# A change to a kernel

A Trainium2 kernel in raw Bass. Each change is traced through the code before it is run; then its result is given, and at the end why.

## The inputs

The reference program's inputs, by name, type and shape:

~~~text
L0_attn_hidden_states: float32 [2, 1024, 512]
L0_attn_Wq: float32 [4096, 512]
L0_attn_Wk: float32 [1024, 512]
L0_attn_Wv: float32 [1024, 512]
L0_attn_Wo: float32 [512, 4096]
L0_ffn_Wq: float32 [64, 512]
L0_ffn_Wr: float32 [48, 64]
L0_ffn_aux_keys: float32 [128, 64]
L0_ffn_aux_values: float32 [128, 512]
L0_ffn_Wvd: float32 [32, 512]
L0_ffn_Wvu: float32 [512, 32]
L0_ffn_Wu1: float32 [128, 512]
L0_ffn_bu1: float32 [128]
L0_ffn_Wu2: float32 [1, 128]
L0_ffn_bu2: float32 [1]
L0_ffn_gate_w1: float32 []
L0_ffn_gate_bias: float32 []
L0_ffn_log_rel: float32 [128]
L1_attn_Wq: float32 [512, 512]
L1_attn_Wk: float32 [512, 128]
L1_attn_Wv: float32 [512, 128]
L1_attn_Wo: float32 [512, 512]
L1_ffn_W: float32 [512, 512]
L1_ffn_bias: float32 [512]
L1_ffn_A: float32 [16, 16, 512]
L1_ffn_Bf: float32 [16, 512, 16]
L1_ffn_coeffs: float32 [16]
L1_ffn_scales: float32 [16]
~~~

## The kernel

This version passes the check below. Parts that the changes do not touch are left out, as marked.

~~~python
from contextlib import ExitStack
import numpy as np
import concourse.bass as bass
from concourse import mybir
F = mybir.dt.float32
R = mybir.dt.float32r
BF = mybir.dt.bfloat16
ALU = mybir.AluOpType
ACT = mybir.ActivationFunctionType
AX = mybir.AxisListType
P = 128
B, S, E = 2, 1024, 512
NT = S // P
EC = E // P
H0, KV0, D0 = 32, 8, 128
GQ = H0 // KV0
KV1, D1 = 8, 16
# ... lines 18 to 26 left out
ST1 = 4 * D1 + 2
ONE = 1
V1W = 32
def build(nc, a, out):
    ctx = ExitStack()
    with ctx:
        def sbuf(stack, name, shape, dt=F):
            return stack.enter_context(nc.sbuf_tensor(name, shape, dt))
        def sem(name):
            return ctx.enter_context(nc.semaphore(name))
        ident = sbuf(ctx, "ident", [P, P])
        ident_r = sbuf(ctx, "ident_r", [P, P], R)
        ident_b = sbuf(ctx, "ident_b", [P, P], BF)
        mask_ge = sbuf(ctx, "mask_ge", [P, P], BF)
        mask_le = sbuf(ctx, "mask_le", [P, P], BF)
# ... lines 42 to 55 left out
        psum = ctx.enter_context(nc.psum_tensor("psum", [P, 8, 512], F))
# ... lines 57 to 94 left out
        with phb:
# ... lines 96 to 110 left out
            k_f = sbuf(phb, "k_f", [P, S])
            w_st = sbuf(phb, "w_st", [P, 2, 512])
            wq_hi = sbuf(phb, "wq_hi", [P, 2, 512], R)
            wq_lo = sbuf(phb, "wq_lo", [P, 2, 512], R)
            wk_hi = sbuf(phb, "wk_hi", [P, 512], R)
            wk_lo = sbuf(phb, "wk_lo", [P, 512], R)
            wv_hi = sbuf(phb, "wv_hi", [P, 512], R)
            wv_lo = sbuf(phb, "wv_lo", [P, 512], R)
            wo_hi = sbuf(phb, "wo_hi", [P, 2, 512], R)
            wo_lo = sbuf(phb, "wo_lo", [P, 2, 512], R)
            stat = sbuf(phb, "stat", [P, 3, 4])
        phd = ExitStack()
        with phd:
            q1 = sbuf(phd, "q1", [P, NT, E])
            k1 = sbuf(phd, "k1", [P, NT, KV1 * D1])
            v1 = sbuf(phd, "v1", [P, NT, KV1, D1 + 1])
            g1 = sbuf(phd, "g1", [P, NT, E])
            bias_b = sbuf(phd, "bias_b", [P, E])
            phc = ExitStack()
            with phc:
                gx = sbuf(phc, "gx", [P, NT, E])
                w1_f = sbuf(phc, "w1_f", [P, EC, W1N + E])
                w1_hi = sbuf(phc, "w1_hi", [P, EC, W1N + E], R)
                w1_lo = sbuf(phc, "w1_lo", [P, EC, W1N + E], R)
                st1 = sbuf(phc, "st1", [P, NT, 6])
                mv1 = sbuf(phc, "mv1", [P, NT, 2])
                rs1 = sbuf(phc, "rs1", [P, NT])
                ra = sbuf(phc, "ra", [P, QK1])
# ... lines 139 to 155 stand in the diff
            "x_loaded", "wa_loaded", "wa_hi_done", "wa_lo_done", "xn_ready", "xT_psum", "xT_hi_done", "xT_lo_done",
            "z_psum", "gelu_in", "gelu_exp", "query_psum", "query_done", "router_psum", "sc_done", "gate_in",
            "gate_exp", "att_in", "att_exp", "att_ready", "eT_psum", "eT_done", "aux_psum", "g0_lin", "g0_exp",
            "g0_ready", "g0_stored",
            "tabs_loaded", "w_loaded0", "w_loaded1", "w_hi_done", "w_ready", "prep_psum", "raw_ready", "swapped", "roped",
            "prep_hi", "prep_done", "v_psum", "v_evac", "scores_ready", "negmax_ready", "exp_done", "recip_ready",
            "ta_full", "tb_full", "ta_evac", "tb_evac", "pv_done", "o_norm", "o_hi_done", "o_lo_done",
# ... lines 163 to 169 stand in the diff
            "sync": ("y_stored0", "y_stored1",),
            "vector": ("y_ready", "xT_lo_done", "tb_evac", "o_norm", "oproj_evac", "qm_max", "pv1_evac", "roped", "qkv_evac", "ffn_lin", "g0_lin",),
            "scalar": ("raw_ready", "exp_done", "ta_evac", "qt_evac", "km_exp", "ctxT_evac", "o_hi_done", "v_evac",),
            "gpsimd": ("w_ready",),
            "tensor": ("pv_done", "scores_ready", "tb_full", "oproj_psum", "qt_psum", "km_psum", "qm_psum", "pv1_psum",),
# ... lines 175 to 178 left out
        def hilo(pe, dst, lhs, rhs, start=True, stop=True):
            (lh, ll), (rh, rl) = lhs, rhs
            pe.matmul(dst, ll, rh, start=start, stop=False)
            pe.matmul(dst, lh, rl, start=False, stop=False)
            return pe.matmul(dst, lh, rh, start=False, stop=stop)
# ... lines 184 to 186 left out
        def w_items(prefetch):
            return [(t, *W_STEP[t]) for t in sorted(W_STEP)
                    if prefetch or t in (1, 5, 7, 9, 30, 31)]
        def w_index(prefetch, kind, j):
            return [x[1:] for x in w_items(prefetch)].index((kind, j)) + 1
        def prep_steps(prefetch):
            own = [(j + 1, 8 * j + 2, 8 * j + 4) for j in range(GQ - 1)]
            return own + ([(4, 24, 25), (5, 27, 28)] if prefetch else [])
# ... lines 195 to 198 left out
        def pv_parts(t):
            c = (t - 6) // 4
            return (c, (t - 6) % 4) if t >= 6 else None
# ... lines 202 to 207 stand in the diff
            give_credit(sp, "sync")
            x_view = a["x"].rearrange("(t p) e -> p t e", p=P)
# ... lines 210 to 217 left out
            for dst, src in pro:
                sp.dma_start(dst, src).then_inc(s["pro_loaded"], 16)
# ... lines 220 to 225 left out
            with sp.Fori(0, B) as b:
# ... lines 227 to 239 left out
                def load_unit(kind, j, g, slot, busy_until):
                    src = w_src[kind]
# ... lines 242 to 244 left out
                    sp.dma_start(w_st[:, slot, :], src[n, :, :]).then_inc(s[f"w_loaded{slot}"], 16)
# ... lines 246 to 270 left out
                sp.dma_start(q1[:], xb).then_inc(s["xx_loaded"], 16)
# ... lines 272 to 274 left out
                sp.wait_ge(s["ffn_done"], NT * (b + 1))
                sp.dma_start(wo1[:], a["wo1"]).then_inc(s["wo1_loaded"], 16)
# ... lines 277 to 284 left out
        def _(pool):
# ... lines 286 to 292 left out
            for m in (ident, ident_b):
                pool.affine_select(out=m[:], in_=m[:], compare_op=ALU.not_equal, fill=1.0, base=0,
                                   pattern=[[-1, P]], channel_multiplier=1)
            pool.affine_select(out=mask_ge[:], in_=mask_ge[:], compare_op=ALU.is_ge, fill=NEG, base=0,
                               pattern=[[1, P]], channel_multiplier=-1)
            pool.affine_select(out=mask_le[:], in_=mask_le[:], compare_op=ALU.is_ge, fill=NEG, base=0,
# ... lines 299 to 306 left out
            with pool.Fori(0, B) as b:
                G0 = b * KV0
                def split_lo(u, kind, j):
# ... lines 310 to 312 left out
                    pool.tensor_tensor(lo, w_st[:, slot, :], hi.bitcast(F), ALU.subtract).then_inc(s["w_ready"], 1)
                for i, (kind, j) in enumerate(W_PRE):
                    split_lo((10 * G0 + i, i), kind, j)
                def group(G, prefetch):
                    for i, (t, kind, j) in enumerate(w_items(prefetch)):
                        split_lo((10 * G + 4 + i, i), kind, j)
                with pool.Fori(0, KV0 - 1) as g:
                    group(G0 + g, True)
# ... lines 321 to 326 stand in the diff
            bank = lambda i: psum[:, i, :]
            pe.wait_ge(s["consts"], 2)
# ... lines 329 to 346 left out
            with pe.Fori(0, B) as b:
                G0 = b * KV0
                pe.wait_ge(s["y_ready"], ONE + NT * b)
                def transposed(t, src, base):
                    pe.wait_ge(s["xn_ready"], base + t + 1)
                    pe.wait_ge(s["xT_lo_done"], ONE + base + max(t - 1, 0))
                    for c in range(EC):
                        last = pe.matmul(bank(t % 2)[:, c * P:(c + 1) * P], src[:, t, c * P:(c + 1) * P], ident[:],
# ... lines 355 to 397 left out
                def group(G, prefetch):
# ... lines 399 to 407 left out
                    def scores(t):
# ... lines 409 to 412 left out
                        sl = 2 * (t % 2)
# ... lines 414 to 416 left out
                        for bi, (lo, n) in enumerate(((0, 512), (512, KEYS - 512))):
                            dst = psum[:, sl + bi, 0:n]
# ... lines 419 to 425 left out
                    def transposes(t):
                        qi = t % NT
                        sl = t % 3
# ... lines 429 to 431 left out
                        for kb in range(NT):
                            if kb == qi:
                                src = stat[:, 2, t % 4:t % 4 + 1].broadcast_to([P, P])
                            else:
                                c = (kb - qi - 1) % NT
                                src = probs[:, sl, c * P:(c + 1) * P]
# ... lines 438 to 442 left out
                    def pv(c, part):
# ... lines 444 to 451 left out
                        for i in (2 * part, 2 * part + 1):
                            kb = pv_keys(c)[i]
# ... lines 454 to 461 left out
                    def oproj(pair, tt, dst):
                        first = 4 * pair + (3 if tt < 4 else 4)
                        if tt % 4 == 0:
                            pe.wait_ge(s["o_lo_done"], CG * G + first)
                            if tt == 0:
                                for i in (0, 1):
                                    pe.wait_ge(s["w_ready"], ONE + wbase + w_index(prefetch, "o", 2 * pair + i))
# ... lines 469 to 472 left out
                    for t in range(TG):
# ... lines 474 to 497 left out
                        if t in preps:
                            pr, half = preps[t]
# ... lines 500 to 523 left out
                for i, p in enumerate(("k", "q")):
                    pe.wait_ge(s["w_ready"], ONE + 10 * G0 + i + 1)
                    for half in range(2):
                        pe.wait_ge(s["raw_ready"], ONE + 10 * G0 + 2 * i + half)
                        prep_lump(None, half, w_slot(p, 0))
                with pe.Fori(0, KV0 - 1) as g:
# ... lines 530 to 532 left out
                for t in range(NT + 1):
                    if t < NT:
                        transposed(t, gx, 2 * NT * b + NT)
                    if t >= 1:
# ... lines 537 to 540 left out
                        if u >= 2:
                            pe.wait_ge(s["qkv_evac"], ONE + NT * b + u - 1)
                            pe.wait_ge(s["ffn_lin"], ONE + NT * b + u - 1)
# ... lines 544 to 546 left out
                                            (w1_hi[:, c, lo:lo + n], w1_lo[:, c, lo:lo + n]), c == 0, c == EC - 1)
                        last.then_inc(s["qkv_psum"], 1)
                        for c in range(EC):
# ... lines 550 to 615 stand in the diff
                    if t < NT:
                        pe.wait_ge(s["ctxT_evac"], ONE + NT * b + max(t - 1, 0))
                        for c in range(EC):
                            last = pe.matmul(psum[:, t % 2, c * P:(c + 1) * P], ctx1[:, t, c * P:(c + 1) * P], ident[:],
                                             start=True, stop=True, is_transpose=True)
                        last.then_inc(s["ctxT_psum"], 1)
                    if t >= 1:
# ... lines 623 to 625 left out
                        for c in range(EC):
                            last = pe.matmul(bank(2 + u % 2), ctxT[:, c, u * P:(u + 1) * P], wo1[:, c, :],
# ... lines 628 to 630 left out
        def _(act):
            give_credit(act, "scalar")
            act.wait_ge(s["consts"], 2)
            act.activation(ident_r[:], ident[:], ACT.Copy)
            act.wait_ge(s["pro_stats"], 3)
            act.activation(pr_sm[:, 7 * B * NT:7 * B * NT + 1], pr_sm[:, 0:1], ACT.Copy).then_inc(s["pro_act"], 1)
            act.activation(pr_sm[:, 7 * B * NT + 1:7 * B * NT + 2], pr_sm[:, 0:1], ACT.Copy).then_inc(s["pro_act"], 1)
# ... lines 638 to 640 left out
            with act.Fori(0, B) as b:
                G0 = b * KV0
                def hi_of(t, base):
                    act.wait_ge(s["xT_psum"], base + t + 1)
                    act.activation(xT_hi[:, :, t * P:(t + 1) * P], psum[:, t % 2, :].rearrange("p (c n) -> p c n", c=EC),
                                   ACT.Copy).then_inc(s["xT_hi_done"], 1)
                act.wait_ge(s["wa_loaded"], 16 * (b + 1))
                act.activation(wa_hi[:], wa_f[:], ACT.Copy).then_inc(s["wa_hi_done"], 1)
# ... lines 649 to 661 left out
                act.activation(sc[:], rep[:], ACT.Exp).then_inc(s["att_exp"], 1)
                act.wait_ge(s["eT_psum"], b + 1)
                act.activation(eT[:].rearrange("p t n -> p (t n)"),
                               psum[:, 2:4, :].rearrange("p a n -> p (a n)"), ACT.Copy).then_inc(s["eT_done"], 1)
# ... lines 666 to 670 left out
                def w_hi(idx, i, kind, j):
                    act.wait_ge(s[f"w_loaded{i % 2}"], 16 * (idx + 1))
                    act.activation(w_slot(kind, j)[0], w_st[:, i % 2, :], ACT.Copy).then_inc(s["w_hi_done"], 1)
                def raw_copy(p, half):
                    act.wait_ge(s["prep_psum"], 2 * p + half + 1)
# ... lines 676 to 679 left out
                def q_hi(p, j, free):
                    act.wait_ge(s["roped"], ONE + p + 1)
                    act.wait_ge(s["scores_ready"], ONE + free)
                    act.activation(qT_hi[:, j % 2, :], q_f[:], ACT.Copy).then_inc(s["prep_hi"], 1)
# ... lines 684 to 689 left out
                def group(G, prefetch):
# ... lines 691 to 709 left out
                    def o_hi(c):
                        j, half = c // 2, c % 2
                        act.wait_ge(s["o_norm"], ONE + CG * G + c + 1)
                        act.wait_ge(s["oproj_psum"], ONE + 2 * NT * G + (0 if j < 2 else 4 + 4 * half))
                        act.activation(oT_hi[:, j % 2, 512 * half:512 * half + 512], o_f[:], ACT.Copy)\
                            .then_inc(s["o_hi_done"], 1)
                    for t in range(TG):
                        exp(t)
                        if t == 1:
                            for half in range(2):
                                act.wait_ge(s["v_psum"], 2 * G + half + 1)
# ... lines 721 to 725 left out
                        if t in raws:
                            pr, half = raws[t]
# ... lines 728 to 750 left out
                    if prefetch:
# ... lines 752 to 756 left out
                for p in range(2):
                    for half in range(2):
                        raw_copy(5 * G0 + p, half)
                k_hi(G0)
                q_hi(5 * G0 + 1, 0, TG * G0)
                with act.Fori(0, KV0 - 1) as g:
# ... lines 763 to 765 left out
                act.activation(w1_hi[:], w1_f[:], ACT.Copy).then_inc(s["w1_hi_done"], 1)
                for t in range(NT + 1):
                    if t < NT:
                        hi_of(t, 2 * NT * b + NT)
                    if t >= 1:
# ... lines 771 to 818 stand in the diff
                                   ACT.Copy).then_inc(s["ctxT_evac"], 1)
        @block.vector
        def _(dve):
            give_credit(dve, "vector")
            N2 = B * NT
            def sm(i, n=N2):
# ... lines 825 to 832 left out
            dve.tensor_scalar(sm(0), mv0[:, :, 1], LN_EPS, None, ALU.add).then_inc(s["pro_stats"], 1)
            dve.memset(sm(6, 2), 0.0)
            dve.wait_ge(s["pro_loaded"], 16 * 16)
            dve.tensor_tensor(pr_mix[:], pr_cs[:, :, 0], pr_cs[:, :, 1], ALU.mult)
            dve.drain()
            for k in range(2):
                last = dve.tensor_scalar(pr_b[:, k, :], pr_b[:, k, :], pr_mix[:, k:k + 1], None, ALU.mult)
                last.then_inc(s["pro_stats"], 1)
            dve.wait_ge(s["pro_pow"], 1)
            dve.tensor_tensor(sm(2), rstd0[:], rstd0[:], ALU.mult)
            dve.drain()
            dve.tensor_tensor(sm(1), sm(2), mv0[:, :, 1], ALU.mult).then_inc(s["pro_stats"], 1)
# ... lines 845 to 864 left out
            with dve.Fori(0, B) as b:
                G0 = b * KV0
                def lo_of(t, base):
                    dve.wait_ge(s["xT_hi_done"], base + t + 1)
                    dve.tensor_tensor(xT_lo[:, :, t * P:(t + 1) * P], psum[:, t % 2, :].rearrange("p (c n) -> p c n", c=EC),
                                      xT_hi[:, :, t * P:(t + 1) * P].bitcast(F), ALU.subtract).then_inc(s["xT_lo_done"], 1)
                dve.wait_ge(s["x_loaded"], 16 * (b + 1))
                dve.wait_ge(s["wa_hi_done"], b + 1)
                dve.tensor_tensor(wa_lo[:], wa_f[:], wa_hi[:].bitcast(F), ALU.subtract).then_inc(s["wa_lo_done"], 1)
# ... lines 874 to 878 left out
                for t in range(NT):
                    dve.tensor_scalar(xn[:, t, :], acc[:, t, :], mean[:, t:t + 1], rstd[:, t:t + 1],
                                      ALU.subtract, ALU.mult).then_inc(s["xn_ready"], 1)
# ... lines 882 to 893 left out
                dve.tensor_tensor(zt[:], zt[:], zb[:], ALU.mult).then_inc(s["gelu_in"], 1)
# ... lines 895 to 908 left out
                dve.tensor_scalar(sig, sig, 0.5, scal_b[:, 0:1], ALU.mult, ALU.add).then_inc(s["gate_in"], 1)
# ... lines 910 to 920 left out
                dve.tensor_scalar(u, u, scal_b[:, 1:2], scal_b[:, 2:3], ALU.mult, ALU.add).then_inc(s["gate_in"], 1)
# ... lines 922 to 948 left out
                dve.tensor_reduce(ssum, sc[:], AX.X, ALU.add).then_inc(s["att_ready"], 1)
# ... lines 950 to 954 left out
                for t in range(NT):
                    dve.wait_ge(s["aux_psum"], NT * b + t + 1)
                    dve.scalar_tensor_tensor(xn[:, t, :], psum[:, 4 + t % 2, :], coef[:, t:t + 1], xn[:, t, :],
                                             ALU.mult, ALU.add).then_inc(s["g0_lin"], 1)
# ... lines 959 to 966 left out
                def rope(p, dst):
# ... lines 968 to 970 left out
                    dve.tensor_tensor(swp[:], swp[:], sinT[:], ALU.mult).then_inc(s["rope_mul"], 1)
                    dve.wait_ge(s["rope_mul"], p + 1)
                    dve.tensor_tensor(dst[:], dst[:], swp[:], ALU.add).then_inc(s["roped"], 1)
# ... lines 974 to 982 left out
                def group(G, prefetch):
# ... lines 984 to 992 left out
                    def recip(t):
                        dve.wait_ge(s["exp_done"], ONE + TG * G + t + 1)
                        dve.reciprocal(stat[:, 2, t % 4:t % 4 + 1], stat[:, 1, t % 4:t % 4 + 1]).then_inc(s["recip_ready"], 1)
# ... lines 996 to 1009 left out
                    def o_lo(c):
                        j, half = c // 2, c % 2
                        dve.wait_ge(s["o_hi_done"], ONE + CG * G + c + 1)
                        sl = (slice(None), j % 2, slice(512 * half, 512 * half + 512))
                        dve.tensor_tensor(oT_lo[sl], o_f[:], oT_hi[sl].bitcast(F), ALU.subtract).then_inc(s["o_lo_done"], 1)
                    def add_out(pair, tt):
                        dve.wait_ge(s["acc_zero"], b + 1)
                        dve.wait_ge(s["oproj_psum"], ONE + 2 * NT * G + NT * pair + tt + 1)
# ... lines 1018 to 1074 left out
                dve.tensor_tensor(w1_lo[:], w1_f[:], w1_hi[:].bitcast(F), ALU.subtract).then_inc(s["w1_lo_done"], 1)
                dve.memset(v1[:, :, :, D1:D1 + 1], 1.0)
                dve.wait_ge(s["x1_rstd"], b + 1)
                def qkv_out(u):
                    dve.wait_ge(s["qkv_psum"], NT * b + u + 1)
                    dve.wait_ge(s["qkv_evac"], ONE + NT * b + u)
                    both = psum[:, 2 + 2 * (u % 2):4 + 2 * (u % 2), :].rearrange("p a n -> p (a n)")
                    nh = QK1 // D1
                    qk = both[:, 0:QK1].rearrange("p (h k d) -> p h k d", k=2, d=D1 // 2)
                    tab = lambda lo, n: cs1[:, u, lo:lo + n].unsqueeze(1).broadcast_to([P, nh, n])
                    rbv = rb[:].rearrange("p (h k d) -> p h k d", k=2, d=D1 // 2)
                    dve.tensor_tensor(ra[:].rearrange("p (h d) -> p h d", d=D1),
                                      both[:, 0:QK1].rearrange("p (h d) -> p h d", d=D1), tab(0, D1), ALU.mult)
                    dve.tensor_tensor(rbv[:, :, 0, :], qk[:, :, 1, :], tab(D1, D1 // 2), ALU.mult)
                    dve.tensor_tensor(rbv[:, :, 1, :], qk[:, :, 0, :], tab(D1 + D1 // 2, D1 // 2), ALU.mult)
                    dve.tensor_copy(v1[:, u, :, 0:D1], both[:, QK1:W1N].rearrange("p (g d) -> p g d", d=D1))
                    dve.drain()
                    dve.tensor_tensor(q1[:, u, :], ra[:, 0:E], rb[:, 0:E], ALU.add)
                    dve.tensor_tensor(k1[:, u, :], ra[:, E:QK1], rb[:, E:QK1], ALU.add).then_inc(s["qkv_evac"], 1)
                    dve.wait_ge(s["ffn_psum"], NT * b + u + 1)
                    dve.tensor_tensor(g_lin[:, u % 2, :], psum[:, 6 + u % 2, :], bias_b[:], ALU.add).then_inc(s["ffn_lin"], 1)
                def silu(u):
                    dve.wait_ge(s["ffn_exp"], NT * b + u + 1)
                    dve.scalar_tensor_tensor(g1[:, u, :], g_exp[:, u % 2, :], 1.0, g_lin[:, u % 2, :],
                                             ALU.add, ALU.mult).then_inc(s["ffn_done"], 1)
                for t in range(NT + 2):
                    if t < NT:
                        dve.tensor_scalar(gx[:, t, :], acc[:, t, :], mv1[:, t, 0:1], rs1[:, t:t + 1],
                                          ALU.subtract, ALU.mult).then_inc(s["xn_ready"], 1)
                        lo_of(t, 2 * NT * b + NT)
                    if 1 <= t <= NT:
                        qkv_out(t - 1)
# ... lines 1107 to 1154 stand in the diff
                        dve.wait_ge(s[f"y_stored{t % 2}"], ONE + 8 * NT * b + 16 * (t // 2))
                    dve.scalar_tensor_tensor(y_sb[:, t % 2, :], psum[:, 2 + t % 2, :], 0.5, g1[:, t, :],
                                             ALU.mult, ALU.mult)
                    dve.drain()
                    dve.tensor_tensor(y_sb[:, t % 2, :], y_sb[:, t % 2, :], acc[:, t, :], ALU.add).then_inc(s["y_ready"], 1)
def tables():
    t = np.arange(S, dtype=np.float32)
# ... lines 1162 to 1166 left out
    inv1 = (np.float32(1.0) / np.float32(500000.0) ** (np.arange(0, D1, 2, dtype=np.float32) / np.float32(D1))).astype(np.float32)
    f1 = (t[:, None] * inv1[None, :]).astype(np.float32).astype(np.float64)
    r1 = float(D1) ** -0.25
    cs1 = np.concatenate([np.cos(f1), np.cos(f1), -np.sin(f1), np.sin(f1)], 1) * r1
    cs1 = cs1.reshape(NT, P, 2 * D1).transpose(1, 0, 2)
    return {k: np.ascontiguousarray(v, dtype=np.float32) for k, v in (("cosT", cosT), ("sinT", sinT), ("cs1", cs1))}
def padded(w, rows, cols):
    o = np.zeros((rows, cols), np.float32)
# ... lines 1175 to 1219 left out
~~~

## The check

Each version is built for the chip and then run in the instruction-level simulator with its race detector on. The run must end, and the outputs must be finite and agree with the reference within bounds. A version can fail by a data race, a semaphore race, a deadlock, NaN or inf, wrong values, a read of memory that it has not written, or a refusal by the build. The simulator fills memory that was never written with NaN and refuses most reads of bytes that still belong to an earlier tile.

## Change 1, to the kernel above

~~~diff
--- before.py
+++ after.py
@@ -139,17 +139,19 @@
                 rb = sbuf(phc, "rb", [P, QK1])
                 g_lin = sbuf(phc, "g_lin", [P, 2, E])
                 g_exp = sbuf(phc, "g_exp", [P, 2, E])
-            q_st = sbuf(phd, "q_st", [P, 2, NT, ST1], R)
+            q_st = sbuf(phd, "q_st", [P, 2, NT, GQ, ST1], R)
             k_st = sbuf(phd, "k_st", [P, NT, ST1], R)
-            kT1 = sbuf(phd, "kT1", [P, S], R)
-            qTa = sbuf(phd, "qTa", [P, S], R)
+            kT1 = sbuf(phd, "kT1", [P, 2, S], R)
+            qTa = sbuf(phd, "qTa", [P, 2, S], R)
             qTb = sbuf(phd, "qTb", [P, 2, S], R)
             nm1 = sbuf(phd, "nm1", [P, 2, NT])
             rc1 = sbuf(phd, "rc1", [P, NT])
-            pT1 = sbuf(phd, "pT1", [P, 2, NT * (NT + 1) // 2, P])
             ctx1 = sbuf(phd, "ctx1", [P, NT, E])
+            wo1 = sbuf(phd, "wo1", [P, EC, E])
+            php = ExitStack()
+            with php:
+                pT1 = sbuf(php, "pT1", [P, 2, NT * (NT + 1) // 2, P])
             ctxT = sbuf(phd, "ctxT", [P, EC, S])
-            wo1 = sbuf(phd, "wo1", [P, EC, E])
             y_sb = sbuf(phd, "y_sb", [P, 2, E])
         s = {n: sem(n) for n in (
             "consts", "pro_loaded", "pro_x", "pro_mm", "pro_evac", "pro_act", "pro_stats", "pro_pow", "pro_weff",
@@ -163,7 +165,7 @@
             "oproj_psum", "oproj_evac", "acc_zero", "pt_zero", "rope_mul",
             "gx_loaded", "x1_ready", "x1_stats", "x1_rstd", "w1_loaded", "w1_hi_done", "w1_lo_done", "qkv_psum",
             "qkv_evac", "ffn_psum", "ffn_lin", "ffn_exp", "ffn_done", "xx_loaded", "x1_mul",
-            "wo1_loaded", "st_hi", "st_ready", "qt_psum", "qt_evac", "kt_evac", "qm_psum", "qm_max", "nm_ready",
+            "wo1_loaded", "st_ready", "qt_psum", "qt_evac", "qm_psum", "qm_max", "nm_ready",
             "km_psum", "km_exp", "pv1_psum", "pv1_evac", "ctxT_psum", "ctxT_evac", "y_psum", "y_ready", "y_stored0", "y_stored1",
         )}
         credited = {
@@ -202,6 +204,14 @@
         def pv_keys(c):
             own = 4 * (c % 2)
             return [(own + 4) % 8 + i for i in range(4)] + [own + i for i in range(4)]
+        PH, XL, XP = 2 * GQ, 8, 4 * 2 * GQ + 4
+        NPAIR = KV1 // 2
+        QCH = NT + NT // 2
+        def x_at(j, what):
+            n = XL + 4 * j + 2 * (j > 1) + 2 * (j > 1 + GQ)
+            return n + {"T1": 0, "K": 2, "T2": 4 if j % GQ == 1 else 2}[what]
+        def q_chunks():
+            return [(i, bi, min(512, (i + 1) * P - 512 * bi)) for i in reversed(range(NT)) for bi in range((i + 4) // 4)]
         block = ctx.enter_context(nc.Block())
         @block.sync
         def _(sp):
@@ -321,6 +331,34 @@
                 group(G0 + KV0 - 1, False)
                 pool.wait_ge(s["x1_stats"], b + 1)
                 pool.tensor_tensor(rs1[:], rs1[:], minus_half[:], ALU.pow).then_inc(s["x1_rstd"], 1)
+                pool.wait_ge(s["qkv_evac"], ONE + NT * (b + 1))
+                pool.wait_ge(s["ffn_done"], NT * (b + 1))
+                def stacks(g, par):
+                    k_src = k1[:].rearrange("p t (g d) -> p t g d", d=D1)[:, :, g, :]
+                    q_src = q1[:].rearrange("p t (g j d) -> p t g j d", j=GQ, d=D1)[:, :, g, :, :]
+                    for o in (0, 1):
+                        pool.tensor_copy(k_st[:, :, o * D1:(o + 1) * D1], k_src)
+                    for o in (0, 2):
+                        pool.tensor_copy(q_st[:, par, :, :, o * D1:(o + 1) * D1], q_src)
+                    pool.memset(k_st[:, :, 4 * D1:ST1].bitcast(F), 1.0)
+                    pool.memset(q_st[:, par, :, :, 4 * D1:ST1].bitcast(F), 0.0)
+                    pool.drain()
+                    for o in (2, 3):
+                        last = pool.tensor_tensor(k_st[:, :, o * D1:(o + 1) * D1], k_src, k_st[:, :, 0:D1].bitcast(F),
+                                                  ALU.subtract)
+                    last.then_inc(s["st_ready"], 1)
+                    for o in (1, 3):
+                        last = pool.tensor_tensor(q_st[:, par, :, :, o * D1:(o + 1) * D1], q_src,
+                                                  q_st[:, par, :, :, 0:D1].bitcast(F), ALU.subtract)
+                    last.then_inc(s["st_ready"], 1)
+                for par in range(2):
+                    if par == 1:
+                        pool.wait_ge(s["qt_psum"], ONE + XP * NPAIR * b + 2)
+                    stacks(par, par)
+                with pool.Fori(0, NPAIR - 1) as n:
+                    for par in range(2):
+                        pool.wait_ge(s["qt_psum"], ONE + XP * (NPAIR * b + n) + x_at(GQ * par + 2, "T2") + 2)
+                        stacks(2 * n + 2 + par, par)
         @block.tensor
         def _(pe):
             give_credit(pe, "tensor")
@@ -550,66 +588,94 @@
                             last = hilo(pe, bank(6 + u % 2), xT(c, u * P, (u + 1) * P),
                                         (w1_hi[:, c, W1N:], w1_lo[:, c, W1N:]), c == 0, c == EC - 1)
                         last.then_inc(s["ffn_psum"], 1)
-                X, QM, KM, Y = 0, 2, 4, 6
-                def stack_T(src, evac_count):
-                    pe.wait_ge(s["qt_evac"], ONE + evac_count)
-                    for t in range(NT):
-                        last = pe.matmul(psum[0:ST1, X + t // 4, (t % 4) * P:(t % 4 + 1) * P].bitcast(R), src[:, t, :],
+                QM, KM, X, Y = 0, 2, 6, 7
+                def stack_T(src, half, x):
+                    pe.wait_ge(s["qt_evac"], ONE + x)
+                    for i in range(4):
+                        last = pe.matmul(psum[0:ST1, X, i * P:(i + 1) * P].bitcast(R), src[:, 4 * half + i, :],
                                          ident_r[:], start=True, stop=True, is_transpose=True)
                     last.then_inc(s["qt_psum"], 1)
-                with pe.Fori(0, KV1) as g:
-                    G = b * KV1 + g
-                    pe.wait_ge(s["qkv_evac"], ONE + NT * (b + 1))
-                    pe.wait_ge(s["ffn_lin"], ONE + NT * (b + 1))
-                    pe.wait_ge(s["st_ready"], 5 * G + 1)
-                    stack_T(k_st, 8 * G)
-                    for step in range(GQ + 2):
-                        ha, hb, hc = step, step - 1, step - 2
-                        if ha < GQ:
-                            pe.wait_ge(s["st_ready"], 5 * G + 2 + ha)
-                            if ha == 0:
-                                pe.wait_ge(s["kt_evac"], G + 1)
-                            stack_T(q_st[:, ha % 2], 8 * G + 2 * ha)
-                            pe.wait_ge(s["qt_evac"], ONE + 8 * G + 2 * ha + 1)
-                        if 0 <= hb < GQ:
-                            pe.wait_ge(s["qt_evac"], ONE + 8 * G + 2 * hb + 2)
-                        for i in range(NT):
-                            if ha < GQ:
-                                n = (i + 1) * P
-                                pe.wait_ge(s["qm_max"], ONE + NT * (GQ * G + ha) + i)
-                                for bi in range((n + 511) // 512):
-                                    w = min(512, n - 512 * bi)
-                                    diag = 512 * bi + w == n
-                                    last = pe.matmul(psum[:, QM + bi, 0:w], qTa[0:ST1, i * P:(i + 1) * P],
-                                                     kT1[0:ST1, 512 * bi:512 * bi + w], start=True, stop=not diag)
-                                    if diag:
-                                        last = pe.matmul(psum[:, QM + bi, w - P:w], ident_b[:], mask_le[:],
-                                                         start=False, stop=True)
-                                last.then_inc(s["qm_psum"], 1)
-                            if 0 <= hb < GQ:
-                                n = S - i * P
-                                pe.wait_ge(s["km_exp"], ONE + NT * (GQ * G + hb) + i)
-                                for bi in range((n + 511) // 512):
-                                    w = min(512, n - 512 * bi)
-                                    q0 = i * P + 512 * bi
-                                    last = pe.matmul(psum[:, KM + bi, 0:w], kT1[0:ST1, i * P:(i + 1) * P],
-                                                     qTb[0:ST1, hb % 2, q0:q0 + w], start=True, stop=bi > 0)
-                                    if bi == 0:
-                                        last = pe.matmul(psum[:, KM, 0:P], ident_b[:], mask_ge[:], start=False, stop=True)
-                                last.then_inc(s["km_psum"], 1)
-                            if 0 <= hc < GQ:
-                                if i == 0:
-                                    pe.wait_ge(s["km_exp"], ONE + NT * (GQ * G + hc + 1))
-                                    pe.wait_ge(s["pv1_evac"], ONE + GQ * G + hc)
-                                for kb in range(i + 1):
-                                    off = kb * NT - kb * (kb - 1) // 2 + (i - kb)
-                                    last = pe.matmul(psum[:, Y, i * V1W:i * V1W + D1 + 1], pT1[:, hc % 2, off, :],
-                                                     v1[:, kb, g, :], start=(kb == 0), stop=(kb == i))
-                        if 0 <= hc < GQ:
-                            last.then_inc(s["pv1_psum"], 1)
-                        if ha < GQ:
-                            pe.wait_ge(s["nm_ready"], GQ * G + ha + 1)
-                            stack_T(q_st[:, ha % 2], 8 * G + 2 * ha + 1)
+                def q_scores(j, h, c):
+                    i, bi, w = q_chunks()[c]
+                    pe.wait_ge(s["qm_max"], ONE + QCH * h + (c - 1 if c >= 2 else 0))
+                    diag = 512 * bi + w == (i + 1) * P
+                    last = pe.matmul(psum[:, QM + c % 2, 0:w], qTa[0:ST1, j % 2, i * P:(i + 1) * P],
+                                     kT1[0:ST1, (j // GQ) % 2, 512 * bi:512 * bi + w], start=True, stop=not diag)
+                    if diag:
+                        last = pe.matmul(psum[:, QM + c % 2, w - P:w], ident_b[:], mask_le[:], start=False, stop=True)
+                    last.then_inc(s["qm_psum"], 1)
+                def k_scores(j, h, i):
+                    n = S - i * P
+                    pe.wait_ge(s["km_exp"], ONE + NT * h + (i - 1 if i >= 2 else 0))
+                    sl = KM + 2 * (i % 2)
+                    for bi in range((n + 511) // 512):
+                        w = min(512, n - 512 * bi)
+                        q0 = i * P + 512 * bi
+                        last = pe.matmul(psum[:, sl + bi, 0:w], kT1[0:ST1, (j // GQ) % 2, i * P:(i + 1) * P],
+                                         qTb[0:ST1, j % 2, q0:q0 + w], start=True, stop=bi > 0)
+                        if bi == 0:
+                            last = pe.matmul(psum[:, sl, 0:P], ident_b[:], mask_ge[:], start=False, stop=True)
+                    last.then_inc(s["km_psum"], 1)
+                def pv1(j, h, g, i):
+                    pe.wait_ge(s["km_exp"], ONE + NT * h + i + 1)
+                    if i == 0:
+                        pe.wait_ge(s["pv1_evac"], ONE + h)
+                    for kb in range(i + 1):
+                        off = kb * NT - kb * (kb - 1) // 2 + (i - kb)
+                        last = pe.matmul(psum[:, Y, i * V1W:i * V1W + D1 + 1], pT1[:, j % 2, off, :],
+                                         v1[:, kb, g, :], start=(kb == 0), stop=(kb == i))
+                    if i == NT - 1:
+                        last.then_inc(s["pv1_psum"], 1)
+                def pair(N, n, prefetch):
+                    for j in range(PH):
+                        h = PH * N + j
+                        one, two = prefetch or j + 1 < PH, prefetch or j + 2 < PH
+                        g = 2 * n + j // GQ
+                        for k in range(NT):
+                            if k > 0:
+                                k_scores(j, h, k)
+                            if one and k < QCH // 2:
+                                q_scores(j + 1, h + 1, 2 * k)
+                                q_scores(j + 1, h + 1, 2 * k + 1)
+                            if k >= 2:
+                                pv1(j, h, g, k - 2)
+                            if two and k in (1, 3):
+                                if k == 1:
+                                    pe.wait_ge(s["st_ready"], 2 * (2 * N + (j + 2) // GQ + 1))
+                                stack_T(q_st[:, ((j + 2) // GQ) % 2, :, (j + 2) % GQ, :], k // 2, XP * N + x_at(j, "T1") + k // 2)
+                            if j % GQ == 1 and (prefetch or j < GQ) and k in (4, 5):
+                                if k == 4:
+                                    pe.wait_ge(s["st_ready"], 2 * (2 * N + j // GQ + 1) + 1)
+                                stack_T(k_st, k - 4, XP * N + x_at(j, "K") + k - 4)
+                            if one and k in (6, 7):
+                                if k == 6:
+                                    pe.wait_ge(s["nm_ready"], h + 2)
+                                stack_T(q_st[:, ((j + 1) // GQ) % 2, :, (j + 1) % GQ, :], k - 6, XP * N + x_at(j, "T2") + k - 6)
+                        pv1(j, h, g, NT - 2)
+                        if one:
+                            pe.wait_ge(s["qt_evac"], ONE + XP * N + x_at(j, "T2") + 2)
+                            k_scores(j + 1, h + 1, 0)
+                        pv1(j, h, g, NT - 1)
+                N0 = NPAIR * b
+                pe.wait_ge(s["qkv_evac"], ONE + NT * (b + 1))
+                pe.wait_ge(s["ffn_lin"], ONE + NT * (b + 1))
+                pe.wait_ge(s["st_ready"], 4 * N0 + 1)
+                for half in range(2):
+                    stack_T(k_st, half, XP * N0 + half)
+                pe.wait_ge(s["st_ready"], 4 * N0 + 2)
+                for j in range(2):
+                    for half in range(2):
+                        stack_T(q_st[:, 0, :, j, :], half, XP * N0 + 2 + 2 * j + half)
+                for c in range(QCH):
+                    q_scores(0, PH * N0, c)
+                pe.wait_ge(s["nm_ready"], PH * N0 + 1)
+                for half in range(2):
+                    stack_T(q_st[:, 0, :, 0, :], half, XP * N0 + 6 + half)
+                pe.wait_ge(s["qt_evac"], ONE + XP * N0 + XL)
+                k_scores(0, PH * N0, 0)
+                with pe.Fori(0, NPAIR - 1) as n:
+                    pair(N0 + n, n, True)
+                pair(N0 + NPAIR - 1, NPAIR - 1, False)
                 pe.wait_ge(s["wo1_loaded"], 16 * (b + 1))
                 pe.wait_ge(s["pv1_evac"], ONE + GQ * KV1 * (b + 1))
                 for t in range(NT + 1):
@@ -771,48 +837,35 @@
                         u = t - 1
                         act.wait_ge(s["ffn_lin"], ONE + NT * b + u + 1)
                         act.activation(g_exp[:, u % 2, :], g_lin[:, u % 2, :], ACT.Tanh, scale=0.5).then_inc(s["ffn_exp"], 1)
-                X, QM, KM, Y = 0, 2, 4, 6
+                QM, KM, X, Y = 0, 2, 6, 7
                 act.wait_ge(s["qkv_evac"], ONE + NT * (b + 1))
                 act.wait_ge(s["ffn_done"], NT * (b + 1))
-                with act.Fori(0, KV1) as g:
-                    G = b * KV1 + g
-                    def stack_evac(dst, n, sm):
-                        act.wait_ge(s["qt_psum"], ONE + n)
-                        act.activation(dst, psum[0:ST1, X:X + 2, :].rearrange("p a n -> p (a n)"), ACT.Copy).then_inc(sm, 1)
-                    def stack_hi(dst, src, order):
-                        for o in order:
-                            last = act.activation(dst[:, :, o * D1:(o + 1) * D1], src, ACT.Copy)
-                        last.then_inc(s["st_hi"], 1)
-                    k_src = k1[:].rearrange("p t (g d) -> p t g d", d=D1)
-                    q_src = q1[:].rearrange("p t (h d) -> p t h d", d=D1)
-                    def q_hi1(j):
-                        act.wait_ge(s["qt_psum"], ONE + 9 * G + (1 + 2 * (j - 1) if j >= 2 else 0))
-                        stack_hi(q_st[:, j % 2], q_src[:, :, GQ * g + j, :], (0, 2))
-                    act.wait_ge(s["qt_psum"], ONE + 9 * G)
-                    stack_hi(k_st, k_src[:, :, g, :], (0, 1))
-                    q_hi1(0)
-                    act.wait_ge(s["km_psum"], ONE + NT * GQ * G)
-                    stack_evac(kT1[0:ST1, :], 9 * G + 1, s["kt_evac"])
-                    for step in range(GQ + 1):
-                        ha, hb = step, step - 1
-                        if ha < GQ:
-                            act.wait_ge(s["qm_psum"], ONE + NT * (GQ * G + ha))
-                            stack_evac(qTa[0:ST1, :], 9 * G + 2 + 2 * ha, s["qt_evac"])
-                            if ha + 1 < GQ:
-                                q_hi1(ha + 1)
-                        if 0 <= hb < GQ:
-                            act.wait_ge(s["pv1_psum"], ONE + GQ * G + max(hb - 1, 0))
-                            for i in range(NT):
-                                n = NT - i
-                                off = i * NT - i * (i - 1) // 2
-                                act.wait_ge(s["km_psum"], ONE + NT * (GQ * G + hb) + i + 1)
-                                act.activation(pT1[:, hb % 2, off:off + n, :].rearrange("p k n -> p (k n)"),
-                                               psum[:, KM:KM + 2, :].rearrange("p a n -> p (a n)")[:, 0:n * P],
-                                               ACT.Exp).then_inc(s["km_exp"], 1)
-                        if ha < GQ:
-                            if ha >= 2:
-                                act.wait_ge(s["km_psum"], ONE + NT * (GQ * G + ha - 1))
-                            stack_evac(qTb[0:ST1, ha % 2, :], 9 * G + 3 + 2 * ha, s["qt_evac"])
+                def stack_evac(dst, half, x):
+                    act.wait_ge(s["qt_psum"], ONE + x + 1)
+                    act.activation(dst[0:ST1, 512 * half:512 * half + 512], psum[0:ST1, X, :], ACT.Copy)\
+                        .then_inc(s["qt_evac"], 1)
+                def pair(N, prefetch):
+                    for j in range(PH):
+                        h = PH * N + j
+                        for i in range(NT):
+                            n = NT - i
+                            off = i * NT - i * (i - 1) // 2
+                            act.wait_ge(s["km_psum"], ONE + NT * h + i + 1)
+                            act.activation(pT1[:, j % 2, off:off + n, :].rearrange("p k n -> p (k n)"),
+                                           psum[:, KM + 2 * (i % 2):KM + 2 * (i % 2) + 2, :]
+                                           .rearrange("p a n -> p (a n)")[:, 0:n * P],
+                                           ACT.Exp).then_inc(s["km_exp"], 1)
+                            if i == 4 and j % GQ == 1 and (prefetch or j < GQ):
+                                stack_evac(kT1[:, (j // GQ + 1) % 2], 0, XP * N + x_at(j, "K"))
+                            if i >= 6 and (prefetch or j + 1 < PH):
+                                stack_evac(qTb[:, (j + 1) % 2], i - 6, XP * N + x_at(j, "T2") + i - 6)
+                N0 = NPAIR * b
+                stack_evac(kT1[:, 0], 0, XP * N0)
+                for half in range(2):
+                    stack_evac(qTb[:, 0], half, XP * N0 + 6 + half)
+                with act.Fori(0, NPAIR - 1) as n:
+                    pair(N0 + n, True)
+                pair(N0 + NPAIR - 1, False)
                 for t in range(NT):
                     act.wait_ge(s["ctxT_psum"], NT * b + t + 1)
                     act.activation(ctxT[:, :, t * P:(t + 1) * P], psum[:, t % 2, :].rearrange("p (c n) -> p c n", c=EC),
@@ -1107,48 +1160,55 @@
                     if t >= 2:
                         silu(t - 2)
                 dve.drain()
-                X, QM, KM, Y = 0, 2, 4, 6
-                dve.memset(k_st[:, :, 4 * D1:ST1].bitcast(F), 1.0)
-                with dve.Fori(0, KV1) as g:
-                    G = b * KV1 + g
-                    k_src = k1[:].rearrange("p t (g d) -> p t g d", d=D1)
-                    q_src = q1[:].rearrange("p t (h d) -> p t h d", d=D1)
-                    def stack_lo(dst, src, order, hi_at, n):
-                        dve.wait_ge(s["st_hi"], n)
-                        for o in order:
-                            last = dve.tensor_tensor(dst[:, :, o * D1:(o + 1) * D1], src,
-                                                     dst[:, :, hi_at * D1:(hi_at + 1) * D1].bitcast(F), ALU.subtract)
-                        return last
-                    def q_lo1(j):
-                        stack_lo(q_st[:, j % 2], q_src[:, :, GQ * g + j, :], (1, 3), 0, 5 * G + 2 + j)
-                        dve.memset(q_st[:, j % 2, :, 4 * D1:ST1].bitcast(F), 0.0).then_inc(s["st_ready"], 1)
-                    stack_lo(k_st, k_src[:, :, g, :], (2, 3), 0, 5 * G + 1).then_inc(s["st_ready"], 1)
-                    q_lo1(0)
-                    for step in range(GQ + 2):
-                        ha, hc = step, step - 2
-                        if ha < GQ:
-                            if ha + 1 < GQ:
-                                q_lo1(ha + 1)
-                            for i in range(NT):
-                                n = (i + 1) * P
-                                dve.wait_ge(s["qm_psum"], ONE + NT * (GQ * G + ha) + i + 1)
-                                dve.tensor_reduce(nm1[:, ha % 2, i:i + 1],
-                                                  psum[:, QM:QM + 2, :].rearrange("p a n -> p (a n)")[:, 0:n],
-                                                  AX.X, ALU.max, negate=True).then_inc(s["qm_max"], 1)
-                            dve.wait_ge(s["qm_max"], ONE + NT * (GQ * G + ha + 1))
-                            dve.wait_ge(s["qt_evac"], ONE + 8 * G + 2 * ha + 1)
-                            dve.tensor_copy(q_st[:, ha % 2, :, 4 * D1], nm1[:, ha % 2, :])
-                            dve.drain()
-                            dve.tensor_tensor(q_st[:, ha % 2, :, 4 * D1 + 1], nm1[:, ha % 2, :],
-                                              q_st[:, ha % 2, :, 4 * D1].bitcast(F), ALU.subtract).then_inc(s["nm_ready"], 1)
-                        if 0 <= hc < GQ:
-                            dve.wait_ge(s["pv1_psum"], ONE + GQ * G + hc + 1)
-                            ov = psum[:, Y, 0:NT * V1W].rearrange("p (t w) -> p t w", w=V1W)
-                            dve.reciprocal(rc1[:], ov[:, :, D1])
-                            dve.drain()
-                            dve.tensor_tensor(ctx1[:].rearrange("p t (h d) -> p t h d", d=D1)[:, :, GQ * g + hc, :],
-                                              ov[:, :, 0:D1], rc1[:].unsqueeze(2).broadcast_to([P, NT, D1]), ALU.mult)\
-                                .then_inc(s["pv1_evac"], 1)
+                QM, KM, X, Y = 0, 2, 6, 7
+                def stack_evac(dst, half, x):
+                    dve.wait_ge(s["qt_psum"], ONE + x + 1)
+                    dve.tensor_copy(dst[0:ST1, 512 * half:512 * half + 512], psum[0:ST1, X, :]).then_inc(s["qt_evac"], 1)
+                def maximum(h, c):
+                    i, bi, w = q_chunks()[c]
+                    dve.wait_ge(s["qm_psum"], ONE + QCH * h + c + 1)
+                    dve.tensor_reduce(nm1[:, bi, i:i + 1], psum[:, QM + c % 2, 0:w], AX.X, ALU.max, negate=True)\
+                        .then_inc(s["qm_max"], 1)
+                def max_rows(j, h):
+                    rows = q_st[:, (j // GQ) % 2, :, j % GQ, 4 * D1:ST1]
+                    dve.drain()
+                    dve.tensor_tensor(nm1[:, 0, 4:NT], nm1[:, 0, 4:NT], nm1[:, 1, 4:NT], ALU.min)
+                    dve.drain()
+                    dve.tensor_copy(rows[:, :, 0], nm1[:, 0, :])
+                    dve.drain()
+                    dve.tensor_tensor(rows[:, :, 1], nm1[:, 0, :], rows[:, :, 0].bitcast(F), ALU.subtract)\
+                        .then_inc(s["nm_ready"], 1)
+                def pair(N, n, prefetch):
+                    for j in range(PH):
+                        h = PH * N + j
+                        one, two = prefetch or j + 1 < PH, prefetch or j + 2 < PH
+                        for c in range(QCH):
+                            if one:
+                                maximum(h + 1, c)
+                            if two and c in (3, 7):
+                                stack_evac(qTa[:, (j + 2) % 2], c // 4, XP * N + x_at(j, "T1") + c // 4)
+                        if one:
+                            max_rows(j + 1, h + 1)
+                        if j % GQ == 1 and (prefetch or j < GQ):
+                            stack_evac(kT1[:, (j // GQ + 1) % 2], 1, XP * N + x_at(j, "K") + 1)
+                        dve.wait_ge(s["pv1_psum"], ONE + h + 1)
+                        ov = psum[:, Y, 0:NT * V1W].rearrange("p (t w) -> p t w", w=V1W)
+                        dve.reciprocal(rc1[:], ov[:, :, D1])
+                        dve.drain()
+                        dve.tensor_tensor(ctx1[:].rearrange("p t (h d) -> p t h d", d=D1)[:, :, PH * n + j, :],
+                                          ov[:, :, 0:D1], rc1[:].unsqueeze(2).broadcast_to([P, NT, D1]), ALU.mult)\
+                            .then_inc(s["pv1_evac"], 1)
+                N0 = NPAIR * b
+                stack_evac(kT1[:, 0], 1, XP * N0 + 1)
+                for j in range(2):
+                    for half in range(2):
+                        stack_evac(qTa[:, j], half, XP * N0 + 2 + 2 * j + half)
+                for c in range(QCH):
+                    maximum(PH * N0, c)
+                max_rows(0, PH * N0)
+                with dve.Fori(0, NPAIR - 1) as n:
+                    pair(N0 + n, n, True)
+                pair(N0 + NPAIR - 1, NPAIR - 1, False)
                 for t in range(NT):
                     dve.wait_ge(s["y_psum"], NT * b + t + 1)
                     if t >= 2:
~~~

### Trace

**1. Hunks in order.**
- Buffers: `q_st` gains a GQ axis. `kT1` and `qTa` gain a 2-slot axis. `wo1` moves ahead of `pT1`. `pT1` sits in `php`, which closes at once, so `ctxT` and `y_sb` reuse its bytes.
- Semaphores: `st_hi` and `kt_evac` are dropped.
- Helpers: `PH=8`, `XL=8`, `XP=36`, `NPAIR=4`, `QCH=12`, `x_at`, `q_chunks`.
- Pool: `stacks` builds hi/lo rows of `k_st` and `q_st`, incrementing `st_ready` twice.
- PE: QM banks 0-1, KM banks 2-5, X bank 6, Y bank 7; `pair` pipelines heads.
- Act: `stack_evac`, exps and `pair`. Vector: maxima, `max_rows`, evacuations, context.

**2. Space and overlays.** `q_st` goes from 4224 to 16896 bytes (+12672); `kT1` and `qTa` add 4096 each, so +20864. The overlay of `ctxT` (16384) and `y_sb` (4096) under `pT1` (36864) saves 20480. Net growth is 384 bytes; the total cannot be formed because lines 42 to 55 are left out.

After `bias_b`, `wo1` now starts at 16896+2112+3·8192+64+32+16384 = 60064 and ends at 68256. If `W1N` is 768 (its line is left out), `phc` places `w1_lo` at 57344 to 77824. Can the `wo1` load overwrite a live `w1_lo`? The load follows `sp.wait_ge(s["ffn_done"], NT * (b + 1))`, and `ffn_done` follows `ffn_psum`, the last matmul that reads `w1_lo`. Closed.

`ctxT` over `pT1`: Act writes `ctxT` after `ctxT_psum`, and PE reaches that only past `pv1_evac` for all heads. Closed within a batch. For `y_sb` against the next batch's `pT1` writes, the ordering on the stores would be in left-out sync lines; not judged.

**3. Pool stacks.** Operands are SBUF only, which suits an engine without PSUM access. `k_src` is [128,8,16] and `q_src` is [128,8,4,16], matching their destinations. The hi copies precede `pool.drain()`, then the lo subtractions read them. The tail rows `4 * D1:ST1` are written by the two memsets before any transpose reads them.

Is a slot overwritten early? Slot 0 serves heads 0-3; head 3's second transpose is issued at j=2, and Pool waits for `x_at(2,"T2")+2`. Slot 1 waits for `x_at(6,"T2")+2`, covering head 7. `k_st` for group 1 is transposed at j=1 and for the next pair at j=5, both before those points. In the prologue, `stacks(1, 1)` waits for two k transposes. No early overwrite.

**4. Maxima and score banks.** `q_chunks` gives two chunks each for rows 7..4 and one for rows 3..0: 12. PE issues 2k and 2k+1 for k<6: 12. Chunk c waits for c-1 maxima, freeing bank c%2; chunks 0 and 1 wait for all 12 of the earlier head. `nm1[:, 1, 4:8]` is written only for rows 4 to 7, which is what the min reads. KM slot i%2 waits for i-1 exps, so exp i-2 has finished. These banks hold.

**5. `pT1` reuse.** The old Act wait on `pv1_psum` is removed. Can exp of head j overwrite slot j%2 while PE still reads it for head j-2? Act waits on `km_psum` of (j,0), which PE issues after `pv1(j-1, NT-2)`, hence after all of head j-2's `pv1`. The Trainium skill's TensorE page says matmuls start and complete in program order, so that increment covers the reads. The removed wait has a substitute.

**6. X-bank counts, ordinary pair.** Every `stack_T` at index x waits `qt_evac >= ONE + x`; its evacuation waits `qt_psum >= ONE + x + 1`. One bank therefore makes each evacuation follow the last, even with Act and Vector both incrementing `qt_evac`. The prologue is k 0-1, head 0 2-3, head 1 4-5, second head 0 6-7: total 8 = `XL`.

By hand in a full pair (base XP·N):
- j=0: T1 8,9; T2 10,11.
- j=1: T1 12,13; K 14,15; T2 16,17.
- j=2: n = 8+8+2 = 18, matching.
- j=5: n = 8+20+2 = 30; T1 30,31; K 32,33; T2 34,35.
- j=6: n = 8+24+4 = 36, matching.
- j=7: n = 40; T2 42,43; then 44 = 36+8, the next pair's j=0.

Do the engines feed each other in the middle? Vector takes T1 halves after chunks 3 and 7, issued at k=1 and k=3 with them. Act takes K half 0 after exp 4; Vector takes half 1 after `max_rows`, whose chunks 10 and 11 precede K half 1 at k=5. T2 waits `nm_ready` h+2, already produced. Full pairs run.

**7. Last pair, `prefetch=False`.** N = 4b+3, base count again 8. Which transposes happen?
- j=0: four, reaching 12.
- j=1: `j < GQ` holds, so K runs: six, reaching 18.
- j=2, 3, 4: four each, reaching 22, 26, 30.
- j=5: `two` is 7 < 8, true, so T1 uses 30,31, reaching 32.

At k=4,5 of j=5 the condition `j % GQ == 1 and (prefetch or j < GQ)` is false: 5 < 4 fails. K is skipped, on Act and Vector too, by the same condition. At k=6 `one` is 6 < 8, true, and PE issues `stack_T(..., k - 6, XP * N + x_at(j, "T2") + k - 6)`.

Does `x_at` know that K was skipped? It has no prefetch argument: `"T2": 4 if j % GQ == 1 else 2` gives 30+4 = 34. PE waits `qt_evac >= ONE + XP*N + 34`, while only 32 evacuations exist beyond the base.

**8. Can anything supply the missing two?** `qt_evac` is incremented only by the two `stack_evac` bodies, plus the one credit given by `scalar`. Act's next evacuation is at i=6 of j=5 and waits `qt_psum >= ONE + XP*N + 35`; `qt_psum` stands at ONE + XP*N + 32, because PE has not issued the transpose. Vector has no X evacuation left: T1 ends at j=5 and the K branch is false.

The next batch lies behind PE in its own queue. PE waits on Act, and Act on PE. Vector then stalls on `pv1_psum` for head 5, because `pv1(5, ..., NT - 1)` lies behind PE's wait. This happens in batch 0, pair 3, head 5, on every schedule.

As a cross-check, the last pair issues 28 transposes and 8+28 = 36, so the batch total equals XP per pair. Balanced totals do not help, since the wait compares with a running index that jumps by two at j=5.

**9. Earlier hazards.** `kT1` slot 1 is rewritten at j=1, after Act has waited for every `km_psum` of the previous pair's head 7 and Vector for its `pv1_psum`. `qTa[:, j % 2]` is rewritten at j for head j+2, after all 12 maxima of head j were consumed. Bank 7 is guarded by `pv1_evac >= ONE + h`. Bank 6's earlier ffn use is covered by the `ffn_lin` wait. No ordering fault appears on this route before batch 0, pair 3.

**10. Weighing.** The certain fault is the `x_at(5, "T2")` offset of 4 where no K transpose was issued in the final pair: PE asks for 34 where 32 is the maximum reachable. The possible `y_sb` overlay hazard concerns batch 1, which is never reached. The forecast is that the run stops with PE, Act and Vector waiting for ever in the first batch.

Verdict before the run: it deadlocks (chance of passing: 3 in 100).

### Result

The version deadlocked.

~~~text
DeadlockException: Deadlock detected!
simulate(): machine quiescent with 16 timeline(s) still parked — deadlock:
  Core 0: ACT waits for PE, PE waits for ACT.
  The program has branches, so an instruction said to be still to come may never run.
  Core 0: ACT is stuck at I-8885 (Activation, kernel.py:845): qt_psum (Sem183) is 141 and must be >= 144. PE I-3891 (Matmult, kernel.py:595) adds 1 on each pass of its loop, and PE is stuck in that loop at I-6719; 71 more instructions would add to it.
  Core 0: PE is stuck at I-6719 (Matmult, kernel.py:595): qt_evac (Sem184) is 141 and must be >= 143. ACT I-8242 (Activation, kernel.py:845) adds 1 on each pass of its loop, a
~~~

## Trying a fix

Steps 7 and 8 found this fault. With b=0, N=3, the base ONE + XP * N is 109. PE's `qt_evac` 141 against 143 is index 34 against 32; ACT's `qt_psum` 141 against 144 is that transpose's evacuation. Head 6 repeats the slip: T1 is skipped too, so 38 must become 34.

~~~diff
--- before.py
+++ after.py
@@ -208,7 +208,8 @@
         NPAIR = KV1 // 2
         QCH = NT + NT // 2
-        def x_at(j, what):
+        def x_at(j, what, prefetch=True):
             n = XL + 4 * j + 2 * (j > 1) + 2 * (j > 1 + GQ)
-            return n + {"T1": 0, "K": 2, "T2": 4 if j % GQ == 1 else 2}[what]
+            skipped = 2 * (j - GQ) if what == "T2" and not prefetch and j > GQ else 0
+            return n + {"T1": 0, "K": 2, "T2": 4 if j % GQ == 1 else 2}[what] - skipped
         def q_chunks():
             return [(i, bi, min(512, (i + 1) * P - 512 * bi)) for i in reversed(range(NT)) for bi in range((i + 4) // 4)]
@@ -651,8 +652,9 @@
                                 if k == 6:
                                     pe.wait_ge(s["nm_ready"], h + 2)
-                                stack_T(q_st[:, ((j + 1) // GQ) % 2, :, (j + 1) % GQ, :], k - 6, XP * N + x_at(j, "T2") + k - 6)
+                                stack_T(q_st[:, ((j + 1) // GQ) % 2, :, (j + 1) % GQ, :], k - 6,
+                                        XP * N + x_at(j, "T2", prefetch) + k - 6)
                         pv1(j, h, g, NT - 2)
                         if one:
-                            pe.wait_ge(s["qt_evac"], ONE + XP * N + x_at(j, "T2") + 2)
+                            pe.wait_ge(s["qt_evac"], ONE + XP * N + x_at(j, "T2", prefetch) + 2)
                             k_scores(j + 1, h + 1, 0)
                         pv1(j, h, g, NT - 1)
@@ -859,5 +861,5 @@
                                 stack_evac(kT1[:, (j // GQ + 1) % 2], 0, XP * N + x_at(j, "K"))
                             if i >= 6 and (prefetch or j + 1 < PH):
-                                stack_evac(qTb[:, (j + 1) % 2], i - 6, XP * N + x_at(j, "T2") + i - 6)
+                                stack_evac(qTb[:, (j + 1) % 2], i - 6, XP * N + x_at(j, "T2", prefetch) + i - 6)
                 N0 = NPAIR * b
                 stack_evac(kT1[:, 0], 0, XP * N0)
~~~

The final pair now uses T2 indices 32, 33 at j=5 and 34, 35 at j=6, ending at 36 = XP, where the next batch's prologue begins. Full pairs and the Pool waits keep the default and are unchanged. No buffer grows. The remaining risk is what the deadlock hid: the end of the batch and batch 1, above all `y_sb` laid over `pT1` while the last stores may still read it; the sync lines that would order this are left out. Chance of passing: 80 in 100.

The patched version passed the check.

The patched version passed, so both batches ran to the end, with the T2 turns of j=5, which carry head 6, at 32 and 33 and those of j=6, which carry head 7, at 34 and 35; it was not run on a chip. The patch cures the fault: each wait now names an index that is reached, and no order, overlap or part of the change is given up. The T2 correction in `x_at` could instead be made by counting the transposes issued.

## Why change 1 failed

The rule comes from the code: a threshold may not exceed the increments that can be made without that wait being passed. Before the change no group skipped a transpose: every pass of `Fori(0, KV1)` made nine transposes and eight `qt_evac` increments, so `9 * G` and `8 * G` with fixed offsets stayed exact. The Trainium skill's page on debugging hangs names unsatisfiable semaphore waits as a cause of hangs, so a chip would hang too (not run).

The trace in hindsight. Step 7 decided it, with step 8 showing that no other engine supplies the missing two. Step 6 calls the `nm_ready` count of h+2 "already produced"; PE may reach that wait at k=6 before `max_rows` has run on Vector, but the count is reachable there, so the step's conclusion holds. Step 2's `w1_lo` placement assumed `W1N` to be 768, whose line is left out, and its `y_sb` doubt rests on left-out sync lines. The deadlock came in batch 0, so it says nothing about that overlay. The patched version leaves the overlay unchanged and passed both batches, so the simulator reported no fault there; the chip is not run. The message bears out that the three full pairs and the last pair up to T1 of j=5 ran.

To carry over. When a closed-form turn index drives semaphore thresholds and any iteration skips some turns, recount the index against the increments issued there at each later turn; a matching total at the end does not show that the steps between agree.
